# A change to a kernel

A Trainium2 kernel in raw Bass. Each change is traced through the code before it is run; then its result is given, and at the end why.

## The inputs

From the reference program:

~~~python
kernel_name = 'mk_macaron_d2_jaxref_r8_d09a91'
~~~

The reference program's inputs, by name, type and shape:

~~~text
L0_attn_x: float32 [2, 1024, 128]
L0_attn_W_Q: float32 [128, 128]
L0_attn_W_K: float32 [128, 128]
L0_attn_W_V: float32 [128, 128]
L0_attn_W_O: float32 [128, 128]
L0_ffn_Wg: float32 [128, 8]
L0_ffn_W_in: float32 [8, 128, 512]
L0_ffn_W_out: float32 [8, 256, 128]
L1_attn_ln1_g: float32 [128]
L1_attn_ln1_b: float32 [128]
L1_attn_in_W: float32 [128, 256]
L1_attn_in_b: float32 [256]
L1_attn_dw_W: float32 [128, 1, 3]
L1_attn_dw_b: float32 [128]
L1_attn_dt_W: float32 [128, 128]
L1_attn_dt_b: float32 [128]
L1_attn_b_W: float32 [128, 128]
L1_attn_b_b: float32 [128]
L1_attn_c_W: float32 [128, 128]
L1_attn_c_b: float32 [128]
L1_attn_a_log: float32 [128]
L1_attn_d_skip: float32 [128]
L1_attn_out_W: float32 [128, 128]
L1_attn_out_b: float32 [128]
L1_attn_ln2_g: float32 [128]
L1_attn_ln2_b: float32 [128]
L1_attn_f1_W: float32 [128, 256]
L1_attn_f1_b: float32 [256]
L1_attn_f2_W: float32 [256, 128]
L1_attn_f2_b: float32 [128]
L1_ffn_w_ln1: float32 [128]
L1_ffn_Wq: float32 [128, 1024]
L1_ffn_Wkva: float32 [128, 48]
L1_ffn_Wkvb: float32 [16, 512]
L1_ffn_Wo: float32 [1024, 128]
L1_ffn_w_ln2: float32 [128]
L1_ffn_Wgate: float32 [128, 8]
L1_ffn_expert_bias: float32 [8]
L1_ffn_Wg: float32 [8, 128, 64]
L1_ffn_Wu: float32 [8, 128, 64]
L1_ffn_Wd: float32 [8, 64, 128]
L1_ffn_sWg: float32 [1, 128, 64]
L1_ffn_sWu: float32 [1, 128, 64]
L1_ffn_sWd: float32 [1, 64, 128]
~~~

## The kernel

This version passes the check below. Parts that the changes do not touch are left out, as marked.

~~~python
import functools
from contextlib import ExitStack
import numpy as np
import concourse.bass as bass
from concourse import mybir
F32 = mybir.dt.float32
F16 = mybir.dt.float16
BF16 = mybir.dt.bfloat16
ALU = mybir.AluOpType
ACT = mybir.ActivationFunctionType
AX = mybir.AxisListType
P = 128
B, S, D = 2, 1024, 128
# ... lines 14 to 17 left out
H = 16
QUAD = 4
NQ = H // QUAD
NN = B * NQ
KT = S // P
HD0 = D // H
# ... lines 24 to 26 left out
ROPE, NOPE, LAT = 32, 32, 16
# ... lines 28 to 34 left out
def diagonal_steps(base, both):
    return ([((p, base, 0, 512),) for p in range(2)]
            + [((p, base + 1, 0, 384), (p, base + 3, 384, 128)) for p in range(2)]
            + [((0, base + 2, 0, 256), (1, base + 2, 256, 256))])
SCORES = tuple(tuple([((p, kt, 0, 512),) for kt in range(4 * ph) for p in range(2)] + diagonal_steps(4 * ph, ph))
               for ph in range(2))
def unit_steps(ph):
    q = 4 * ph
    return tuple([tuple((p, q + i, q + i, 1, i * P, 0) for i in range(4)) for p in range(2)]
                 + [((p, q + 1, q, 1, 0, 1), (p, q + 3, q, 3, P, 1)) for p in range(2)]
                 + [tuple((p, q + 2, q, 2, 256 * p, 1) for p in range(2))]
                 + [((p, i, 0, 4, 0, 2),) for i in range(4, 4 * ph + 4) if ph for p in range(2)])
UNITS = (unit_steps(0), unit_steps(1))
def group_of_step(ph, i):
    return min(i // 2, len(SCORES[ph]) // 2)
NGRP = tuple(len(x) // 2 + 1 for x in SCORES)
def group_pieces(ph, g):
    return [(kt, off if g < NGRP[ph] - 1 else 0, w) for p, kt, off, w in SCORES[ph][2 * g] if p == 0]
def masked(ph, g):
    return g >= NGRP[ph] - 3
NG = sum(NGRP)
NPR = 4
# ... lines 57 to 63 stand in the diff
            "lath": 1.02, "latl": 1.22, "rot": 7.6, "ffl": 0.6, "ffe": 0.6, "ffm": 1.3}
    LAND = {"crow": 2.2, "send": 2.5, "put": 3.0, "kput": 2.5}
    def __init__(self, latent):
        self.latent = latent
        self.needs, self.streams, self.frees = {}, {}, {}
        self.build()
        self.simulate()
    def add(self, eng, stream, task, *needs):
        self.needs[task] = [x for x in needs if x is not None]
        self.streams.setdefault((eng, stream), []).append(task)
        return task
    def build(self):
        lat, add = self.latent, self.add
        if lat:
            self.prologue_latent()
        else:
            self.prologue_plain()
        for n in range(NN):
            b = n // NQ
            for ph in range(2):
                for i in range(len(UNITS[ph])):
                    u = add("PE", "un", ("un", n, ph, i), ("put", n), ("kput", b) if lat else None)
                    r = add("DVE", "red", ("red", n, ph, i), u)
                    self.frees[u] = [r]
                add("DVE", "m4", ("m4", n, ph), r, ("turn", n - 1, ph) if n else None)
                tn = add("PE", "turn", ("turn", n, ph), ("m4", n, ph))
                self.frees[tn] = [add("DVE", "ct", ("ct", n, ph), tn, ("crow", n - 1, ph) if n else None)]
                add("SP", "crow", ("crow", n, ph), ("ct", n, ph))
                for i in range(len(SCORES[ph])):
                    g = group_of_step(ph, i)
                    old = self.group_before(group(n, ph, g) - NPR)
                    s = add("PE", "sc", ("sc", n, ph, i), ("crow", n, ph))
                    extra = None
                    if lat and n == 0 and ph == 0 and g in (1, 2):
                        extra = ("ffm", 2 * g - 1)
                    x = add("ACT", "exp", ("exp", n, ph, i), s, ("pv",) + old if old else None, extra)
                    self.frees[s] = [x]
                    if i % 2 == 0 and i + 1 < len(SCORES[ph]):
                        continue
                    need = [x]
                    if g == 0:
                        need += [self.phase_before(n, ph, "ev"), ("vc", 0) if lat else ("vs", n)]
                    add("PE", "pv", ("pv", n, ph, g), *need)
# ... lines 107 to 114 stand in the diff
                self.frees[s] = [add("DVE", "add", ("add", n, ph), s, ("ffm", 3) if lat else None)]
            if not lat:
                add("POOL", "vs", ("vs", n), ("vc", b), ("pv", n - 2, 1, NGRP[1] - 1) if n >= 2 else None)
    def prologue_plain(self):
        add = self.add
        for b in range(B):
            for w in range(2):
                q = add("PE", "pre", ("qk", b, w))
                h = add("ACT", "pre", ("qkh", b, w), q)
                self.frees[q] = [h, add("DVE", "pre", ("qkl", b, w), h)]
            v = add("PE", "pre", ("val", b))
            self.frees[v] = [add("ACT", "pre", ("vc", b), v)]
            add("SP", "put", ("send", b), ("qkl", b, 1))
            for m in range(b * NQ, b * NQ + NQ):
                add("SP", "put", ("put", m), ("send", b), ("put", m - 2) if m >= 2 else None)
    def prologue_latent(self):
        add = self.add
# ... lines 132 to 134 left out
        add("DVE", "pre", ("xql", 0), ("xqh", 0))
        add("DVE", "pre", ("xql", 1), ("xqh", 1))
        add("DVE", "pre", ("wql", 0), ("wqh", 0))
        for b in range(B):
            q = add("PE", "pre", ("key", b))
            m = add("DVE", "pre", ("km", b), q)
            h = add("ACT", "pre", ("kh", b), q)
            lo = add("DVE", "pre", ("kl", b), h)
            self.frees[q] = [m, lo]
            r = add("POOL", "pre", ("krot", b), m)
            add("SP", "kput", ("kput", b), r, lo)
            if not b:
                v = add("PE", "pre", ("val", 0))
                self.frees[v] = [add("ACT", "pre", ("vc", 0), v)]
                for t in (2, 3):
                    add("ACT", "pre", ("xqh", t))
                    add("POOL", "pre", ("xql", t), ("xqh", t))
# ... lines 152 to 155 left out
        for m in range(NN):
            bt = []
            for kind in range(3):
                q = add("PE", "bld", ("bld", m, kind), ("xql", 1 if m < NQ else 3), ("wql", 0))
                if kind < 2:
                    bt.append(add("DVE", "bt", ("bt", m, kind), q, ("rot", m - 1) if m else None))
                    self.frees[q] = [bt[-1]]
                else:
                    h = add("ACT", "lath", ("lath", m), q, ("send", m - 1) if m else None)
                    self.frees[q] = [add("DVE", "latl", ("latl", m), h)]
            add("POOL" if m else "DVE", "rot", ("rot", m), bt[-1], ("send", m - 1) if m else None)
            add("SP", "put", ("send", m), ("rot", m), ("latl", m), ("put", m - 2) if m >= 2 else None)
            add("SP", "put", ("put", m), ("send", m), ("sc", m - 4, 1, len(SCORES[1]) - 1) if m >= 4 else None)
    @staticmethod
    def group_before(g):
# ... lines 171 to 173 left out
        return (n, 0, g) if g < NGRP[0] else (n, 1, g - NGRP[0])
    @staticmethod
    def phase_before(n, ph, kind):
        return (kind, n, 0) if ph else (kind, n - 1, 1) if n else None
    def cost(self, task):
        kind = task[0]
        if kind in ("sc", "exp"):
# ... lines 181 to 186 left out
        if kind == "pv":
            return sum(x[2] for x in group_pieces(*task[2:4])) * 0.0017
        if kind in ("un", "red"):
# ... lines 190 to 195 left out
        if kind == "val" and self.latent:
            return 1.2
        if kind == "vc" and self.latent:
            return 0.4
        if task == ("rot", 0):
            return 3.6
        return self.COST[kind]
    MODE = {"sc": 1, "un": 1, "pv": 2}
    def priority(self, eng, task, t):
        kind = task[0]
        if eng == "PE":
# ... lines 207 to 213 left out
            elif kind == "un":
                if units >= 2 or lead > 4:
                    return None
                v = (1.9 if lead <= 2 else 2.1) + units
            elif kind == "pv":
                g = group(*task[1:])
                e = self.at["exp"]
                ahead = group(e[1], e[2], group_of_step(e[2], e[3])) - g
                v = 2.5 if ahead >= 3 else 3.5
            elif kind == "bld":
                m = task[1] - self.at["un"][1]
                if m > 2:
                    return None
                v = 1.8 if m <= 1 else 3.2
# ... lines 228 to 241 stand in the diff
    def simulate(self):
        engines = ("PE", "ACT", "DVE", "POOL", "SP")
        self.order = {e: [] for e in engines}
        self.pair, self.owner_before = {}, {}
        self.held, self.last_owner = {}, {}
        self.at = {"un": ("un", 0, 0, 0), "sc": ("sc", 0, 0, 0), "exp": ("exp", 0, 0, 0)}
        self.mode = 0
        heads = {s: 0 for s in self.streams}
        free = {e: 0.0 for e in engines}
        seen, self.start = {}, {}
        left = len(self.needs)
        t = 0.0
        while left:
            for s in ("pair0", "pair1", "pair2", "misc"):
                own = self.held.get(s)
                if own and all(seen.get(x, 1e9) + 0.1 <= t for x in self.frees[own]):
                    del self.held[s]
            for e in engines:
                if free[e] > t:
                    continue
                best = None
                for s, h in heads.items():
                    if s[0] != e or h == len(self.streams[s]):
                        continue
                    task = self.streams[s][h]
                    if any(seen.get(x, 1e9) > t for x in self.needs[task]):
# ... lines 268 to 274 stand in the diff
                    v = self.priority(e, task, t)
                    if v is not None and (best is None or v < best[0]):
                        best = (v, s, task, room)
                if best is None:
                    continue
                _, s, task, room = best
                heads[s] += 1
                left -= 1
                c = self.cost(task)
                if e == "PE":
                    m = self.MODE.get(task[0], 3)
                    c += 0.1 * (m != self.mode)
                    self.mode = m
                if room:
                    r = min(room, key=lambda x: seen.get(self.frees[self.last_owner[x]][-1], 0)
                            if x in self.last_owner else -1.0)
                    self.owner_before[task] = self.last_owner.get(r)
                    self.pair[task] = int(r[4:]) if r != "misc" else None
# ... lines 293 to 298 left out
                seen[task] = t + c + self.LAND.get(task[0], 0.2 if e == "PE" else 0.1)
# ... lines 300 to 311 left out
def build_program(nc, a, out):
    with ExitStack() as ctx:
        def sb(name, shape, dt=F32):
            return ctx.enter_context(nc.sbuf_tensor(name, shape, dt))
        def sem(name):
            return ctx.enter_context(nc.semaphore(name))
# ... lines 318 to 322 left out
        PR = sb("PR", [P, NPR, QUAD, TT])
        VS = sb("VS", [P, 2, KT, QUAD, 32])
        OS = sb("OS", [P, S])
        ON = sb("ON", [P, S])
        RX = sb("RX", [P, S])
# ... lines 328 to 349 left out
        wo0 = sb("wo0", [P, NQ, P])
        wo1 = sb("wo1", [P, NQ, P])
        w_lat = sb("w_lat", [P, NQ, P])
        wq0 = sb("wq0", [P, 3, P])
        w_rt0 = sb("w_rt0", [P, E])
        brow = sb("brow", [P, E])
        colp = sb("colp", [P, 20])
        wqn = HLw[0:32, 0:2048].rearrange("p (h m) -> p h m", h=H)
        wkb = HLw[0:32, 2048:2560].rearrange("p (h m) -> p h m", h=H)
        won = [x[0:32, :].rearrange("p (h m) -> p h m", h=H // 2) for x in (OS, ON)]
        mean_w = sb("mean_w", [P, P])
        identf = sb("identf", [P, P])
        idA = sb("idA", [P, 2, P], BF16)
        maskA = sb("maskA", [P, 2, P], BF16)
        maskB = sb("maskB", [P, 2, P], BF16)
# ... lines 365 to 372 stand in the diff
        M4 = sb("M4", [P, 2, 16])
        CT = sb("CT", [16, 2, P], F16)
        rt = PRf[:, 5120:7680].rearrange("p (n c) -> p n c", n=10)
        ohb = sb("ohb", [P, 256], BF16)
        gT = sb("gT", [P, P])
        def pr_part(o, n):
            return PRf[:, o:o + n]
        NSQ = pr_part(0, 2048).rearrange("p (a t) -> p a t", a=NT)
        NRS = pr_part(2048, 4096).rearrange("p (a b t) -> p a b t", a=NT, b=2)
        GB = pr_part(0, 8192).rearrange("p (a e t) -> p a e t", a=2, e=E)
        GE0 = HLw[:, 0:1536].rearrange("p (a t) -> p a t", a=3)
        HF = HLw[:, 1536:4096].rearrange("p (a t) -> p a t", a=NHF)
        XH, XL = (YA[:, :].bitcast(F16)[:, i * T:(i + 1) * T] for i in range(2))
        QSh = QS[:, :, :].rearrange("p h s -> p (h s)")
        WIH, WIL = (QSh[:, i * 4096:(i + 1) * 4096].rearrange("p (e f) -> p e f", e=E) for i in range(2))
# ... lines 388 to 409 left out
        ps = [ctx.enter_context(nc.psum_tensor(f"ps{i}", [P, 2, TT], F32)) for i in range(4)]
        def bank(i):
            return ps[i // 2][:, i % 2, :]
        OUT, MISC = ps[3][:, 0, :], ps[3][:, 1, :]
        gate_d = nc.dram_tensor("gates", (4, E, T), F32, kind="Internal").ap()
        qk_d = nc.dram_tensor("qk", (B, 2, H, 24, S), F16, kind="Internal").ap()
        q_d = nc.dram_tensor("q", (2, 2, QUAD, 64, S), F16, kind="Internal").ap()
# ... lines 417 to 420 left out
        s_const = sem("s_const")
# ... lines 422 to 428 left out
        s_y1 = sem("s_y1")
        s_rpe, s_rdv, s_rac = sem("s_rpe"), sem("s_rdv"), sem("s_rac")
        s_gw = sem("s_gw")
        s_xh, s_xl = sem("s_xh"), sem("s_xl")
        s_wh, s_wlo = sem("s_wh"), sem("s_wlo")
        s_gg = sem("s_gg")
        s_hf = sem("s_hf")
        s_gb = [sem(f"s_gb{g}") for g in range(4)]
        s_ag, s_ge, s_out = sem("s_ag"), sem("s_ge"), sem("s_out")
        s_hg = sem("s_hg")
        s_zero = sem("s_zero")
        s_cdma = sem("s_cdma")
        s_sc = sem("s_sc")
        s_un = sem("s_un")
        s_exp = sem("s_exp")
# ... lines 444 to 450 stand in the diff
        s_proj = sem("s_proj")
        s_add = sem("s_add")
        s_m4 = sem("s_m4")
        s_turn = sem("s_turn")
        s_ct = sem("s_ct")
        s_vs = sem("s_vs")
        s_qk = sem("s_qk")
        s_qkh = sem("s_qkh")
        s_qkl = sem("s_qkl")
        s_val = sem("s_val")
        s_vc = sem("s_vc")
        s_wqh = sem("s_wqh")
        s_wql = sem("s_wql")
        s_xqh = sem("s_xqh")
# ... lines 465 to 470 left out
        s_krot = sem("s_krot")
# ... lines 472 to 504 left out
        def sp_load(sp):
            sp.dma_start(PRf[:, 0:T].rearrange("p (i d) -> p i d", i=NTT),
                         a["x"].rearrange("(i p) d -> p i d", p=P)).then_inc(s_x0, 16)
            loads = [
                (w_rt0[:, :], a["Wg0"]), (wq0[:, :, :], a["Wqkv0"].rearrange("n p m -> p n m")),
                (wo0[:, :, :], a["WoPad0"].rearrange("g p m -> p g m")),
                (brow[:, :], a["expert_bias"].to_broadcast([P, E])), (colp[:, 0:19], a["cols"]), (colw[:, 0:2], a["colw"]),
                (w_inp[:, :, :], a["in_W"].rearrange("p (c m) -> p c m", c=2)),
                (w_dbc[:, 0, :], a["dt_W"]), (w_dbc[:, 1, :], a["b_W"]), (w_dbc[:, 2, :], a["c_W"]),
                (w_outp[:, :], a["out_W"]),
                (w_f1[:, :, :], a["f1_W"].rearrange("p (c m) -> p c m", c=2)),
                (w_f2[:, :, :], a["f2_W"].rearrange("(c p) m -> p c m", p=P)),
            ]
            for dst, src in loads:
                sp.dma_start(dst, src).then_inc(s_w, 16)
            load_moe_weights(sp)
            for dst, src in ((wqn, a["wqn"]), (wkb, a["wkb"]), (won[0], a["won"][:, 0:H // 2]),
                             (won[1], a["won"][:, H // 2:H])):
                sp.dma_start(dst, src).then_inc(s_wc, 16)
        N_WFIRST = 16 * 13
# ... lines 525 to 534 stand in the diff
            ch.up(pool.memset(lessall[:, :], -1.0))
            ch.up(pool.memset(goon[:, :], 1.0))
            ch.wait()
            pool.affine_select(out=identf[:, :], in_=identf[:, :], compare_op=ALU.not_equal, fill=1.0, base=0,
                               pattern=[[-1, P]], channel_multiplier=1).then_inc(s_const, 1)
            for w in range(2):
                rows = slice(64 * w, 64 * w + 64)
                pool.wait_ge(s_const, 3 * w + 1)
                pool.affine_select(out=idA[rows, :, :], in_=idA[rows, :, :], compare_op=ALU.not_equal, fill=1.0,
                                   base=0, pattern=[[64, 2], [-1, P]], channel_multiplier=1).then_inc(s_const, 1)
                pool.affine_select(out=maskA[rows, :, :], in_=maskA[rows, :, :], compare_op=ALU.is_ge, fill=-BIG,
                                   base=0, pattern=[[64, 2], [-1, P]], channel_multiplier=1).then_inc(s_const, 1)
                pool.affine_select(out=maskB[rows, :, :], in_=maskB[rows, :, :], compare_op=ALU.is_ge, fill=-BIG,
                                   base=0, pattern=[[-64, 2], [1, P]], channel_multiplier=-1).then_inc(s_const, 1)
            pool.wait_ge(s_const, 7)
# ... lines 550 to 560 stand in the diff
            for e in range(E):
                ins = pool.memset(desc[:, e:e + 1], float(E - e))
            pool.memset(epsc[:, 0:1], EPS)
            ins = pool.memset(epsc[:, 1:2], EPS * EPS)
            ins.then_inc(s_const, 1)
        def pe_load(pe):
            pe.wait_ge(s_const, N_CONST)
            pe.wait_ge(s_x0, 16)
            for i in range(NTT):
                ins = pe.transpose(bank(i // 4)[:, (i % 4) * P:(i % 4 + 1) * P],
                                   PRf[:, i * P:(i + 1) * P], identf[:, :])
                if i % 4 == 3:
                    ins.then_inc(s_ld, 1)
        def dve_load(dve):
            for t in range(NT):
# ... lines 576 to 613 left out
        def act_norm(act, k, mode, ch):
# ... lines 615 to 621 left out
            for t in range(NT):
                act.wait_ge(s_var, 4 * k + t + 1)
                act.activation(NRS[:, t, w, :], bank(4 + t), ACT.Ln, bias=epsc[:, w:w + 1],
# ... lines 625 to 630 left out
        def act_first_factor(act, ch):
            ch.wait()
            act.preload_act_table_set(LN_EXP)
            for t in range(NT):
                ch.up(act.activation(NRS[:, t, 0, :], NRS[:, t, 0, :], ACT.Ln, bias=epsc[:, 0:1]))
# ... lines 636 to 643 left out
        def pe_router(pe, r, kn, w, cap):
# ... lines 645 to 655 left out
            ins = pe.transpose(bank(3)[:, 0:P], rt[:, 0, 0:P], identf[:, :])
# ... lines 657 to 768 left out
        def moe_schedule(r):
            plan = moe_plan(r)
            per = len(plan)
            each = per // moe_chunks(r)
            rows = []
            for u in range(NT * per):
                t, i = divmod(u, per)
                chunk = i // each + 2
                rows.append((u, t, plan[i], chunk if t == 0 and i % each == 0 and chunk < moe_chunks(r) else None,
# ... lines 778 to 781 left out
        def pool_moe(pool, r):
            base, per = ag_base(r), len(moe_plan(r))
            for u, t, (n, _, gate, _, _), _, _ in moe_schedule(r):
# ... lines 785 to 788 left out
                pool.wait_ge(s_ge, base + u + 1)
                pool.tensor_tensor(GE0[:, u % 3, :], GE0[:, u % 3, :], GB[:, t % 2, gate, :], ALU.mult).then_inc(s_gg, 1)
        def pe_moe(pe, r):
            base, plan = ag_base(r), moe_plan(r)
            per, (xh, xl) = len(plan), moe_parts(r)
# ... lines 794 to 797 left out
            def out_mm(v):
                t, i = divmod(v, per)
                n, _, _, _, down = plan[i]
                pe.wait_ge(s_hf, base + v + 1)
# ... lines 802 to 806 left out
            for u, t, (n, chunk, _, ws, _), _, _ in moe_schedule(r):
# ... lines 808 to 811 left out
                if u >= 3:
                    pe.wait_ge(s_hf, base + u - 2)
# ... lines 814 to 820 left out
        def act_moe(act, r):
            base, plan = ag_base(r), moe_plan(r)
            per, (xh, _) = len(plan), moe_parts(r)
# ... lines 824 to 833 left out
            for u, t, (n, _, _, _, _), chunk, tile in moe_schedule(r):
                act.wait_ge(s_ag, base + u + 1)
                if u >= 3:
                    act.wait_ge(s_hf, base + u - 2)
# ... lines 838 to 843 left out
        def dve_moe(dve, r, ch):
            base, plan = ag_base(r), moe_plan(r)
            per, (xh, xl) = len(plan), moe_parts(r)
# ... lines 847 to 855 left out
            def update(t):
                dve.wait_ge(s_out, base + (t + 1) * per)
# ... lines 858 to 869 left out
            for u, t, (n, _, _, _, _), chunk, tile in moe_schedule(r):
                dve.wait_ge(s_gg, base + u + 1)
                dve.wait_ge(s_ge, base + u + 1)
                if u >= NHF:
                    dve.wait_ge(s_out, base + u - NHF + 1)
# ... lines 875 to 890 left out
        SC0 = float(np.float32(1.0) / np.sqrt(np.float32(HD0)))
# ... lines 892 to 901 left out
        def q_slots(k, n):
            return 2 * n if k == 0 else 4 * (n % 4)
        def hq(ph):
            return slice(ph * TT, (ph + 1) * TT)
        def two(x):
            return x.rearrange("p (h t) -> p h t", t=TT)
        K_A = (PRf[32:64, 6144:7168], OS[32:64, :])
        K_B = (PRf[32:64, 7168:8192], RX[32:64, :])
        def pe_bank_free(pe, c, owner):
            if owner is None:
                return
            kind, args = owner[0], owner[1:]
            if kind == "sc":
                pe.wait_ge(s_exp, c("exp", *args))
            elif kind == "un":
# ... lines 917 to 924 stand in the diff
                pe.wait_ge(s_bt, c("bt", *args))
            elif kind == "bld":
                pe.wait_ge(s_latl, c("latl", args[0]))
            elif kind == "qk":
                pe.wait_ge(s_qkl, c("qkl", *args))
            elif kind == "val":
                pe.wait_ge(s_vc, c("vc", *args))
            else:
                pe.wait_ge(s_km, c("km", *args))
                pe.wait_ge(s_kl, c("kl", *args))
        def pe_unit(pe, k, n, ph, i, pair):
            unit = UNITS[ph][i]
            diag = unit[0][5] == 0
            if diag:
                for half in range(2):
# ... lines 940 to 953 left out
        def pe_scores(pe, k, n, ph, i, pair):
            diag = masked(ph, group_of_step(ph, i))
            for p, kt, off, cols in SCORES[ph][i]:
                sl, b = q_slots(k, n) + p, n // NQ
                terms = [(sl, sl, 1)] if k == 0 else [(b, sl, 1), (2 + b, sl, 0), (b, sl + 2, 0)]
                for j, (ks, qs, crow) in enumerate(terms):
                    for w in range(2):
                        rows = slice(64 * w, 64 * w + CROW + crow)
                        ins = pe.matmul(ps[pair][:, w, off:off + cols], KS[rows, ks, kt * P:(kt + 1) * P],
                                        QS[rows, qs, (ph + 1) * TT - cols:(ph + 1) * TT], start=(j == 0),
                                        stop=(j == len(terms) - 1 and not diag))
                for half in range(2 if diag else 0):
                    for w in range(2):
                        rows = slice(64 * w, 64 * w + 64)
                        ins = pe.matmul(ps[pair][:, w, off:off + P], idA[rows, half, :], maskB[rows, half, :],
                                        start=False, stop=(half == 1))
# ... lines 970 to 976 stand in the diff
                pe.wait_ge(s_wl, N_WL)
            for task in plan.order["PE"]:
                kind, args = task[0], task[1:]
                pair = plan.pair.get(task)
                if task in plan.pair:
                    pe_bank_free(pe, c, plan.owner_before[task])
                if kind == "sc":
                    n, ph, i = args
                    if i == 0:
                        pe.wait_ge(s_crow[ph], crow_value(k, n))
                    pe_scores(pe, k, n, ph, i, pair).then_inc(s_sc, 1)
                elif kind == "un":
                    n, ph, i = args
                    if ph == 0 and i == 0:
                        pe.wait_ge(s_stk[n % 2], stk_value(k, n))
                        if k:
                            pe.wait_ge(s_kdma[n // NQ], 160 * k)
                        elif n == 0:
                            pe.wait_ge(s_zero, ZERO[0])
                            pe.wait_ge(s_cdma, 96)
                    pe_unit(pe, k, n, ph, i, pair).then_inc(s_un, 1)
                elif kind == "pv":
# ... lines 999 to 1007 stand in the diff
                            pe.wait_ge(s_vc, c("vc", 0))
                            pe.wait_ge(s_zero, ZERO[1])
                    buf = group(n, ph, g) % NPR
                    for kt, off, cols in group_pieces(ph, g):
                        for j in range(QUAD):
                            v = VS[:, n % 2, kt, j, :] if k == 0 else V1[:, n // NQ, kt, :]
                            ins = pe.matmul(OUT[32 * j:32 * j + 32, TT - cols:TT], v, PR[:, buf, j, off:off + cols],
                                            start=(g == 0), stop=(g == NGRP[ph] - 1))
                    ins.then_inc(s_pv, 1)
                elif kind == "turn":
# ... lines 1018 to 1027 stand in the diff
                    pe.matmul(MISC, w_o[:, n % NQ, :], ON[:, hq(ph)], start=True, stop=True).then_inc(s_proj, 1)
                elif kind == "qk":
                    b, w = args
                    for h in range(2):
                        ins = pe.matmul(ps[pair][:, h, :], wq0[:, w, :], XN[:, tsl(2 * b + h)], start=True, stop=True)
                    ins.then_inc(s_qk, 1)
                elif kind == "val" and k == 0:
                    b, = args
                    for i in range(KT):
                        ins = pe.matmul(ps[pair][:, i // 4, (i % 4) * P:(i % 4 + 1) * P],
                                        XN[:, (KT * b + i) * P:(KT * b + i + 1) * P], wq0[:, 2, :],
                                        start=True, stop=True)
                    ins.then_inc(s_val, 1)
                elif kind == "val":
                    for i in range(NTT):
                        ins = pe.matmul(ps[pair][:, 0, i * LAT:(i + 1) * LAT], XN[:, i * P:(i + 1) * P],
                                        w_kva[:, 0:LAT], start=True, stop=True)
                    ins.then_inc(s_val, 1)
                elif kind == "key":
# ... lines 1047 to 1050 left out
                else:
                    m, w = args
                    pe.wait_ge(s_wql, k)
                    if m < NQ:
                        pe.wait_ge(s_xqlv, c("xql", 1) - 2 * (k - 1))
# ... lines 1056 to 1064 left out
        def act_attn(act, k, ch):
            plan, c = plan_of(k > 0), counter(k)
# ... lines 1067 to 1071 left out
            for task in plan.order["ACT"]:
                kind, args = task[0], task[1:]
                if kind == "exp":
# ... lines 1075 to 1077 left out
                    pair = plan.pair[("sc", n, ph, i)]
                    act.wait_ge(s_sc, c("sc", n, ph, i))
                    if slot >= NPR:
                        act.wait_ge(s_pv, c("pv", *plan.group_before(slot - NPR)))
                    elif k and slot in (1, 2):
                        act.wait_ge(s_y1, fused + 2 * slot)
                    if i < LASTS[ph]:
                        p = i % 2
                        dst, src = PR[:, slot % NPR, 2 * p:2 * p + 2, :], ps[pair][:, :, :]
                    else:
                        dst = PR[:, slot % NPR, :, 0:256].rearrange("a (p w) t -> a w p t", w=2)
                        src = ps[pair][:, :, :].rearrange("a w (p t) -> a w p t", p=2)
                    act.activation(dst, src, ACT.Exp, scale=0.125 if k else 1.0).then_inc(s_exp, 1)
                elif kind == "ev":
                    n, ph = args
                    act.wait_ge(s_pv, c("pv", n, ph, NGRP[ph] - 1))
                    if n:
                        act.wait_ge(s_on, c("on", n - 1, ph))
                    elif k and ph == 0:
                        act.wait_ge(s_krot, 6 * k)
# ... lines 1098 to 1105 stand in the diff
                    act.activation(RX[:, hq(ph)], RX[:, hq(ph)], ACT.Exp, scale=-1.0).then_inc(s_rx, 1)
                elif kind == "qkh":
                    b, w = args
                    act.wait_ge(s_qk, c("qk", b, w))
                    act.activation(two(HL[:, 2 * w, b * S:(b + 1) * S]), ps[plan.pair[("qk", b, w)]][:, :, :], ACT.Copy,
                                   scale=(SC0, 1.0)[w]).then_inc(s_qkh, 1)
                elif kind == "vc" and k == 0:
                    b, = args
                    act.wait_ge(s_val, c("val", b))
                    act.copy(two(YA[:, b * S:(b + 1) * S]), ps[plan.pair[("val", b)]][:, :, :]).then_inc(s_vc, 1)
                elif kind == "vc":
                    act.wait_ge(s_val, c("val", 0))
                    act.wait_ge(s_zero, ZERO[1])
                    act.copy(V1[:, :, :, 0:LAT], ps[plan.pair[("val", 0)]][:, 0, 0:NTT * LAT]
                             .rearrange("p (b a c) -> p b a c", b=B, c=LAT)).then_inc(s_vc, 1)
# ... lines 1121 to 1127 left out
                elif kind == "kh":
                    b, = args
                    act.wait_ge(s_key, c("key", b))
                    act.copy(two(HL[0:32, b, S:2 * S]), ps[plan.pair[("key", b)]][0:32, :, :]).then_inc(s_kh, 1)
                elif kind == "lath":
# ... lines 1133 to 1136 left out
                    act.activation(two(HL[:, 2, 0:S]), ps[plan.pair[("bld", m, 2)]][:, :, :], ACT.Copy,
                                   scale=1.0 / W_UP).then_inc(s_lath, 1)
                elif kind == "ffl":
                    t, = args
                    act.activation(NRS[:, t, 0, :], NRS[:, t, 0, :], ACT.Ln, bias=epsc[:, 0:1]).then_inc(s_ffl, 1)
# ... lines 1142 to 1145 left out
        def dve_attn(dve, k, ch):
            plan, c = plan_of(k > 0), counter(k)
            if k:
                dve.wait_ge(s_wl, N_WL)
            for task in plan.order["DVE"]:
                kind, args = task[0], task[1:]
                if kind == "red":
                    n, ph, i = args
                    dve.wait_ge(s_un, c("un", n, ph, i))
                    bnk = ps[plan.pair[("un", n, ph, i)]]
# ... lines 1156 to 1163 left out
                    else:
                        for p, qt, _, nk, off, part in unit:
                            ins = dve.tensor_reduce(BM[:, ph, :, p, qt - 4 * ph, part], bnk[:, :, off:off + nk * P],
                                                    AX.X, ALU.max)
                    ins.then_inc(s_red, 1)
                elif kind == "m4":
                    n, ph = args
                    dve.wait_ge(s_red, c("red", n, ph, LASTU[ph]))
                    if n:
                        dve.wait_ge(s_turn, c("turn", n - 1, ph))
                    dve.tensor_reduce(M4[:, ph, :], BM[:, ph, :, :, :, :].rearrange("a w p q i -> a (w p q) i"),
                                      AX.X, ALU.max).then_inc(s_m4, 1)
                elif kind == "ct":
                    n, ph = args
                    dve.wait_ge(s_turn, c("turn", n, ph))
# ... lines 1179 to 1184 stand in the diff
                    if k and n == 0 and ph == 0:
                        dve.wait_ge(s_y1, NT * (FUSED.index(NORM_OF[k]) + 1))
                    x = dest[k][:, tsl(2 * (n // NQ) + ph)]
                    dve.tensor_tensor(x, x, MISC, ALU.add).then_inc(s_add, 1)
                elif kind == "qkl":
                    b, w = args
                    dve.wait_ge(s_qkh, c("qkh", b, w))
                    tok = slice(b * S, (b + 1) * S)
                    dve.scalar_tensor_tensor(out=two(HL[:, 2 * w + 1, tok]), in0=ps[plan.pair[("qk", b, w)]][:, :, :],
                                             scalar=(SC0, 1.0)[w], in1=two(HL[:, 2 * w, tok]), op0=ALU.mult,
                                             op1=ALU.subtract).then_inc(s_qkl, 1)
                elif kind == "xql":
                    t, = args
                    dve.wait_ge(s_xqh, c("xqh", t))
                    dve.tensor_tensor(XQL[:, tsl(t)], XN[:, tsl(t)], XQH[:, tsl(t)], ALU.subtract).then_inc(s_xqlv, 1)
                elif kind == "wql":
# ... lines 1201 to 1207 left out
                elif kind == "km":
                    b, = args
                    dve.wait_ge(s_key, c("key", b))
                    bnk = ps[plan.pair[("key", b)]]
                    dve.tensor_tensor(two(K_A[b]), bnk[32:64, :, :], two(cosT[32:64, :]), ALU.mult)
                    dve.tensor_tensor(two(K_B[b]), bnk[64:96, :, :], two(sinT[64:96, :]), ALU.mult).then_inc(s_km, 1)
                elif kind == "kl":
                    b, = args
                    dve.wait_ge(s_kh, c("kh", b))
                    dve.tensor_tensor(two(HL[0:32, 2 + b, S:2 * S]), ps[plan.pair[("key", b)]][0:32, :, :],
                                      two(HL[0:32, b, S:2 * S]), ALU.subtract).then_inc(s_kl, 1)
                elif kind == "bt":
# ... lines 1220 to 1225 left out
                    dve.scalar_tensor_tensor(out=BT[:, 2 * w:2 * w + 2, :], in0=ps[plan.pair[("bld", m, w)]][:, :, :],
                                             scalar=1.0 / W_UP, in1=two((cosT, sinT)[w]), op0=ALU.mult,
                                             op1=ALU.mult).then_inc(s_bt, 1)
                elif kind == "rot":
                    dve.wait_ge(s_bt, c("bt", 0, 1))
# ... lines 1231 to 1235 left out
                else:
                    m, = args
                    dve.wait_ge(s_lath, c("lath", m))
                    dve.scalar_tensor_tensor(out=two(HL[:, 3, 0:S]), in0=ps[plan.pair[("bld", m, 2)]][:, :, :],
# ... lines 1240 to 1248 left out
        def pool_attn_setup(pool, k):
            if k:
# ... lines 1251 to 1253 left out
                pool.memset(V1[:, :, :, LAT:LAT + 1].rearrange("p b a c -> p (b a) c"), 1.0).then_inc(s_zero, 1)
# ... lines 1255 to 1261 left out
            pool.memset(VS[:, :, :, :, HD0:HD0 + 1].rearrange("p n a j c -> p (n a j) c"), 1.0).then_inc(s_zero, 1)
        def pool_attn(pool, k, ch):
            plan, c = plan_of(k > 0), counter(k)
# ... lines 1265 to 1269 left out
            for place, task in enumerate(plan.order["POOL"]):
                kind, args = task[0], task[1:]
                before = plan.order["POOL"][place - 1] if place else ("start",)
                if before[0] == "krot":
                    pool.wait_ge(s_krot, 6 * (k - 1) + 3 * (before[1] + 1))
                if kind == "on":
                    n, ph = args
                    pool.wait_ge(s_rx, c("rx", n, ph))
                    if n:
                        pool.wait_ge(s_proj, c("proj", n - 1, ph))
                    pool.tensor_tensor(ON[:, hq(ph)], OS[:, hq(ph)], RX[:, hq(ph)], ALU.mult).then_inc(s_on, 1)
                elif kind == "vs":
                    n, = args
                    pool.wait_ge(s_vc, c("vc", n // NQ))
                    if n >= 2:
                        pool.wait_ge(s_pv, c("pv", n - 2, 1, NGRP[1] - 1))
                    src = V0[:, (n // NQ) * KT:(n // NQ + 1) * KT, (n % NQ) * 32:(n % NQ + 1) * 32]
                    pool.tensor_copy(VS[:, n % 2, :, :, 0:HD0],
                                     src.rearrange("p i (j d) -> p i j d", j=QUAD)).then_inc(s_vs, 1)
                elif kind == "xql":
# ... lines 1290 to 1293 left out
                elif kind == "krot":
# ... lines 1295 to 1297 left out
                    pool.wait_ge(s_km, c("km", b))
                    if before[0] == "xql":
# ... lines 1300 to 1302 left out
                    elif before[0] == "rot":
                        pool.wait_ge(s_rot, rot_value(k, before[1]))
                    pool.tensor_tensor(hi, K_A[b], K_B[b], ALU.add).then_inc(s_krot, 1)
                    pool.tensor_tensor(K_A[b], K_A[b], K_B[b], ALU.add).then_inc(s_krot, 1)
                    pool.wait_ge(s_krot, done + 2)
                    pool.tensor_tensor(lo, K_A[b], hi, ALU.subtract).then_inc(s_krot, 1)
                elif kind == "rot":
                    m, = args
                    pool.wait_ge(s_bt, c("bt", m, 1))
# ... lines 1312 to 1327 left out
        def sp_attn(sp, k):
            plan, c = plan_of(k > 0), counter(k)
# ... lines 1330 to 1333 left out
            for task in plan.order["SP"]:
                kind, args = task[0], task[1:]
                if kind == "crow":
                    n, ph = args
                    sp.wait_ge(s_ct, c("ct", n, ph))
                    for w in range(2):
                        for p in range(2):
                            sp.dma_start(QS[64 * w + CROW:64 * w + CROW + 1, q_slots(k, n) + p, hq(ph)],
                                         CT[8 * w + 4 * p:8 * w + 4 * p + 4, ph, :]).then_inc(s_crow[ph], 16)
                elif kind == "send" and k == 0:
                    b, = args
                    sp.wait_ge(s_qkl, c("qkl", b, 1))
# ... lines 1346 to 1359 left out
                elif kind == "send":
# ... lines 1361 to 1365 left out
                    sp.wait_ge(s_latl, c("latl", m))
# ... lines 1367 to 1380 left out
                else:
                    b, = args
                    sp.wait_ge(s_krot, 6 * (k - 1) + 3 * (b + 1))
                    sp.wait_ge(s_kl, c("kl", b))
# ... lines 1385 to 1401 left out
        def pe_comp(pe):
# ... lines 1403 to 1406 left out
            for h in range(H):
                g, j = divmod(h, QUAD)
# ... lines 1409 to 1411 left out
        def act_comp(act):
# ... lines 1413 to 1415 left out
            act.copy(wo1[:, :, :].rearrange("p g m -> p (g m)"), bank(7)).then_inc(s_compd, 1)
# ... lines 1417 to 1443 left out
        def act_scan(act, ch):
# ... lines 1445 to 1465 left out
            for t in range(NT):
                act.activation(DEC[:, tsl(t)], DEC[:, tsl(t)], ACT.Ln, bias=1.0).then_inc(s_sa, 1)
# ... lines 1468 to 1553 left out
        def pe_store(pe):
            pe.wait_ge(s_xup, xup_base["end", 0])
            for i in range(NTT):
                ins = pe.transpose(bank(i // 4)[:, (i % 4) * P:(i % 4 + 1) * P], XT[:, i * P:(i + 1) * P], identf[:, :])
# ... lines 1558 to 1573 left out
        @block.sync
        def _(sp):
            sp_load(sp)
            sp_attn_consts(sp)
            sp_gates(sp, 0, False)
            sp_attn(sp, 0)
            sp.wait_ge(s_xup, 12)
            sp_gates(sp, 1, False)
            sp_last_weights(sp)
            sp_attn(sp, 1)
            sp_gates(sp, 2, True)
            sp_attn(sp, 2)
            sp_gates(sp, 3, True)
            sp_store(sp)
        @block.gpsimd
# ... lines 1589 to 1595 stand in the diff
            pool_moe(pool, 1)
            pool_attn_setup(pool, 1)
            pool_attn(pool, 1, ch)
            pool_moe(pool, 2)
            pool_scan(pool)
            pool_attn(pool, 2, ch)
            pool_moe(pool, 3)
        @block.scalar
        def _(act):
            ch = Chain(act, s_act)
            act.wait_ge(s_const, N_CONST)
            act_norm(act, 0, "plain", ch)
            act_router(act, 0)
            act_comp(act)
            act_moe(act, 0)
# ... lines 1611 to 1660 left out
        def _(dve):
            ch = Chain(dve, s_dve)
            dve_load(dve)
            dve.wait_ge(s_const, N_CONST)
# ... lines 1665 to 1706 left out
def layouts(i):
# ... lines 1708 to 1712 left out
    wo = np.zeros((NQ, QUAD, 32, D), f)
    wo[:, :, 0:HD0, :] = g["L0_attn_W_O"].T.reshape(NQ, QUAD, HD0, D)
# ... lines 1715 to 1730 left out
    d["w_kva"] = np.concatenate([kva[:, :LAT], pad, kva[:, LAT:],
                                 kva[:, LAT:].reshape(D, ROPE // 2, 2)[..., ::-1].reshape(D, ROPE)], axis=1)
    d["wqn"] = wq[:, :, :NOPE].transpose(2, 1, 0)
    kb = np.zeros((NOPE, H, 32), f)
    kb[:, :, :LAT] = g["L1_ffn_Wkvb"].reshape(LAT, H, NOPE).transpose(2, 1, 0)
# ... lines 1736 to 1753 left out
~~~

## The check

Each version is built for the chip and then run in the instruction-level simulator with its race detector on. The run must end, and the outputs must be finite and agree with the reference within bounds. A version can fail by a data race, a semaphore race, a deadlock, NaN or inf, wrong values, a read of memory that it has not written, or a refusal by the build. The simulator fills memory that was never written with NaN and refuses most reads of bytes that still belong to an earlier tile.

## Change 1, to the kernel above

~~~diff
--- before.py
+++ after.py
@@ -57,7 +57,7 @@
 def group(n, ph, g):
     return n * NG + ph * NGRP[0] + g
 class Plan:
-    COST = {"turn": 0.2, "sel": 0.95, "proj": 0.95, "ev": 0.6, "ln": 0.6, "rx": 0.6, "m4": 0.25, "ct": 0.25,
+    COST = {"turn": 0.2, "den": 0.69, "proj": 0.95, "ev": 0.6, "ln": 0.6, "rx": 0.6, "m4": 0.25, "ct": 0.25,
             "add": 0.69, "on": 1.3, "crow": 1.6, "qk": 1.75, "qkh": 1.02, "qkl": 1.22, "val": 1.9,
             "vc": 1.02, "vs": 0.5, "send": 2.4, "put": 1.6, "xqh": 0.6, "xql": 0.69, "wqh": 1.8, "wql": 2.1,
             "key": 1.75, "km": 2.5, "kh": 1.02, "kl": 1.22, "krot": 7.6, "kput": 4.0, "bld": 1.35, "bt": 1.22,
@@ -107,8 +107,8 @@
                 last = ("pv", n, ph, NGRP[ph] - 1)
                 add("ACT", "ev", ("ev", n, ph), last, ("on", n - 1, ph) if n else None,
                     ("krot", 1) if lat and n == 0 and ph == 0 else None)
-                s = add("PE", "sel", ("sel", n, ph), ("ev", n, ph))
-                self.frees[s] = [add("ACT", "ln", ("ln", n, ph), s)]
+                s = add("DVE", "den", ("den", n, ph), ("ev", n, ph))
+                add("ACT", "ln", ("ln", n, ph), s)
                 add("ACT", "rx", ("rx", n, ph), ("ln", n, ph))
                 add("POOL", "on", ("on", n, ph), ("rx", n, ph), ("proj", n - 1, ph) if n else None)
                 s = add("PE", "proj", ("proj", n, ph), ("on", n, ph))
@@ -228,14 +228,14 @@
                 if sum(1 for x in self.held.values() if x[0] == "bld") >= (2 if task[1] == 0 else 1):
                     return None
             else:
-                v = {"turn": 0, "qk": 1, "key": 1, "val": 1.9, "sel": 2.6, "proj": 2.7}[kind]
+                v = {"turn": 0, "qk": 1, "key": 1, "val": 1.9, "proj": 2.7}[kind]
                 if task == ("key", 1) and self.at["un"][2] == 0:
                     return None
             if self.mode == self.MODE.get(kind, 3):
                 v -= 0.4
             return v
         order = {"ACT": ("xqh", "qkh", "wqh", "kh", "ev", "lath", "vc", "ln", "exp", "rx", "ffl", "ffe"),
-                 "DVE": ("ct", "m4", "xql", "qkl", "wql", "bt", "rot", "km", "latl", "kl", "add", "red"),
+                 "DVE": ("ct", "m4", "den", "xql", "qkl", "wql", "bt", "rot", "km", "latl", "kl", "add", "red"),
                  "POOL": ("vs", "krot", "xql", "rot", "on", "ffm"),
                  "SP": ("crow", "kput", "send", "put")}[eng]
         return order.index(kind)
@@ -268,7 +268,7 @@
                         continue
                     room = None
                     if task in self.frees:
-                        kinds = ("misc",) if task[0] in ("turn", "sel", "proj") else ("pair0", "pair1", "pair2")
+                        kinds = ("misc",) if task[0] in ("turn", "proj") else ("pair0", "pair1", "pair2")
                         room = [x for x in kinds if x not in self.held]
                         if not room:
                             continue
@@ -365,8 +365,6 @@
         lessall = sb("lessall", [P, P], BF16)
         goon = sb("goon", [P, 256])
         onesb = sb("onesb", [P, P], BF16)
-        sel0 = sb("sel0", [P, P])
-        sel1 = sb("sel1", [P, P])
         desc = sb("desc", [P, E])
         epsc = sb("epsc", [P, 5])
         BM = sb("BM", [P, 2, 2, 2, 4, 3])
@@ -444,7 +442,7 @@
         s_red = sem("s_red")
         s_pv = sem("s_pv")
         s_ev = sem("s_ev")
-        s_sel = sem("s_sel")
+        s_den = sem("s_den")
         s_ln = sem("s_ln")
         s_rx = sem("s_rx")
         s_on = sem("s_on")
@@ -525,10 +523,10 @@
         def load_moe_weights(sp):
             sp.dma_start(w_in, a["W_in"].rearrange("e p f -> p e f")).then_inc(s_wm, 16)
             sp.dma_start(w_out, a["W_out"].rearrange("e (c p) o -> p e c o", p=P)).then_inc(s_wm, 16)
-        N_CONST = 15
+        N_CONST = 13
         def pool_const(pool):
             ch = Chain(pool, s_pool)
-            for m in (identf, sel0, sel1):
+            for m in (identf,):
                 ch.up(pool.memset(m[:, :], 0.0))
             for m in (idA, maskA, maskB):
                 ch.up(pool.memset(m[:, :, :], 0.0))
@@ -550,11 +548,6 @@
             pool.affine_select(out=lessall[:, :], in_=lessall[:, :], compare_op=ALU.is_ge, fill=0.0, base=0,
                                pattern=[[-1, P]], channel_multiplier=1).then_inc(s_const, 1)
             pool.memset(goon[:, :].rearrange("p (e b) -> p e b", e=E)[:, :, 0:1], 0.0).then_inc(s_const, 1)
-            for m, r in ((sel0, HD0), (sel1, LAT)):
-                pool.affine_select(out=m[:, :].rearrange("p (j c) -> p j c", j=QUAD),
-                                   in_=m[:, :].rearrange("p (j c) -> p j c", j=QUAD),
-                                   compare_op=ALU.not_equal, fill=1.0, base=-r,
-                                   pattern=[[-32, QUAD], [0, 32]], channel_multiplier=1).then_inc(s_const, 1)
             pool.memset(onesb[:, :], 1.0).then_inc(s_const, 1)
             pool.memset(mean_w[:, :], 1.0 / D).then_inc(s_const, 1)
             pool.memset(BM[:, :, :, :, :, :].rearrange("p a b c d e -> p (a b c d e)"), -3e38).then_inc(s_const, 1)
@@ -917,8 +910,6 @@
                 pe.wait_ge(s_red, c("red", *args))
             elif kind == "turn":
                 pe.wait_ge(s_ct, c("ct", *args))
-            elif kind == "sel":
-                pe.wait_ge(s_ln, c("ln", *args))
             elif kind == "proj":
                 pe.wait_ge(s_add, c("add", *args))
             elif kind == "bld" and args[1] < 2:
@@ -970,7 +961,7 @@
             return ins
         def pe_attn(pe, k, kn):
             plan, c = plan_of(k > 0), counter(k)
-            w_o, sel_w = (wo1, sel1) if k else (wo0, sel0)
+            w_o = wo1 if k else wo0
             pe.wait_ge(s_xn, 4 * (kn + 1))
             pe.wait_ge(s_w, N_WFIRST)
             if k:
@@ -999,9 +990,8 @@
                     n, ph, g = args
                     pe.wait_ge(s_exp, c("exp", n, ph, min(2 * g + 1, LASTS[ph])))
                     if g == 0:
-                        old = plan.phase_before(n, ph, "ev")
-                        if old:
-                            pe.wait_ge(s_ev, c(*old))
+                        if n or ph:
+                            pe.wait_ge(s_ev, c(*plan.phase_before(n, ph, "ev")))
                         if k == 0:
                             pe.wait_ge(s_vs, c("vs", n))
                         else:
@@ -1018,10 +1008,6 @@
                     n, ph = args
                     pe.wait_ge(s_m4, c("m4", n, ph))
                     pe.transpose(MISC[0:16, 0:P], M4[:, ph, :], identf[:, :]).then_inc(s_turn, 1)
-                elif kind == "sel":
-                    n, ph = args
-                    pe.wait_ge(s_ev, c("ev", n, ph))
-                    pe.matmul(MISC, sel_w[:, :], OS[:, hq(ph)], start=True, stop=True).then_inc(s_sel, 1)
                 elif kind == "proj":
                     n, ph = args
                     pe.wait_ge(s_on, c("on", n, ph))
@@ -1098,8 +1084,8 @@
                     act.copy(OS[:, hq(ph)], OUT).then_inc(s_ev, 1)
                 elif kind == "ln":
                     n, ph = args
-                    act.wait_ge(s_sel, c("sel", n, ph))
-                    act.activation(RX[:, hq(ph)], MISC, ACT.Ln).then_inc(s_ln, 1)
+                    act.wait_ge(s_den, c("den", n, ph))
+                    act.activation(RX[:, hq(ph)], RX[:, hq(ph)], ACT.Ln).then_inc(s_ln, 1)
                 elif kind == "rx":
                     n, ph = args
                     act.wait_ge(s_ln, c("ln", n, ph))
@@ -1179,6 +1165,10 @@
                     if n or k:
                         dve.wait_ge(s_crow[ph], crow_value(k, n - 1))
                     dve.tensor_copy(CT[:, ph, :], MISC[0:16, 0:P]).then_inc(s_ct, 1)
+                elif kind == "den":
+                    n, ph = args
+                    dve.wait_ge(s_ev, c("ev", n, ph))
+                    dve.stream_shuffle(RX[:, hq(ph)], OS[:, hq(ph)], [LAT if k else HD0] * 32).then_inc(s_den, 1)
                 elif kind == "add":
                     n, ph = args
                     dve.wait_ge(s_proj, c("proj", n, ph))
@@ -1589,7 +1579,7 @@
         def _(pool):
             pool_const(pool)
             ch = Chain(pool, s_pool)
-            ch.n = 8
+            ch.n = 6
             pool_attn_setup(pool, 0)
             pool_moe(pool, 0)
             pool_attn(pool, 0, ch)
~~~

### Trace

1. Hunks in order.
 - `COST`: "sel" becomes "den" at 0.69.
 - `build`: PE task sel becomes DVE task den with need `("ev", n, ph)`; ln needs den and frees no PSUM slot.
 - `priority`: sel leaves the PE table, den enters the DVE list.
 - `simulate`: the misc slot serves turn and proj only.
 - SBUF: `sel0` and `sel1`, [128,128] F32 each, removed.
 - Semaphore `s_sel` becomes `s_den`.
 - `N_CONST` 15 to 13; the memset loop covers `identf` only; two `affine_select`s go.
 - `pe_bank_free` loses its sel branch; `pe_attn` loses `sel_w` and the sel matmul; the pv wait is rewritten.
 - ACT ln reads `RX` instead of `MISC`.
 - DVE gains a `stream_shuffle` from `OS` to `RX`.
 - `ch.n` 8 to 6.

2. Constants: does `s_const` still reach its total? identf gives 1; two trips of three selects (idA, maskA, maskB) give 7, so `pool.wait_ge(s_const, 3 * w + 1)` asks 1 and 4, then `wait_ge(s_const, 7)`. After that: lessall 8, goon 9, onesb 10, mean_w 11, BM 12, final `ins.then_inc` 13. The old list had two more, 15. `N_CONST = 13` is exact, so no consumer hangs and none leaves early.

3. Chain on `s_pool`: the `ch.up` calls are identf (1), idA, maskA, maskB (4), lessall and goon (6). Before, sel0 and sel1 made 8. The second Chain starts from `ch.n = 6`, the value actually reached. It agrees.

4. What does the shuffle compute? The old matrix, with `base=-r`, `pattern=[[-32, QUAD], [0, 32]]`, `channel_multiplier=1`, put 1.0 where p - 32j = r. Output partition 32j+c therefore received row 32j+r of `OS`. The new mask `[LAT if k else HD0] * 32` has 32 entries, 8 for k=0 (HD0 = 128/16) and 16 for k>0. Within each 32-partition quadrant, every output takes partition 8 or 16: sources 8, 40, 72, 104 or 16, 48, 80, 112. Middle trip j=2, k=0: old row 64+8=72, new 72. Those rows hold the sums from the ones columns, `VS[..., HD0:HD0 + 1]` and `V1[..., LAT:LAT + 1]`, and pv writes `OUT[32 * j:32 * j + 32, ...]`. The values match the old selection, without passing through a matmul.

5. Is the operand legal? `OS` and `RX` are F32 SBUF tensors [128, 1024]; `hq(ph)` takes 512 columns, starting at partition 0 on both sides. The Trainium skill's VectorE page lists STREAM_SHUFFLE among Vector operations and its 32-way permute among the front-end modes. Its GPSIMD page ties free any-quadrant routing to at most 32 active partitions, but this mask stays inside each quadrant. The call's positional order is destination, source, as in the kernel's other Vector copies; its signature is not shown. One tensor input means the two-input quadrant hang does not arise.

6. Who writes `OS` before den reads it? `act.copy(OS[:, hq(ph)], OUT).then_inc(s_ev, 1)` covers all 128 partitions, and den has `dve.wait_ge(s_ev, c("ev", n, ph))`. Read after write is ordered. Can ev(n+1, ph) overwrite `OS` during den(n, ph)? ev waits `s_on` for (n, ph); on waits `s_rx`, rx waits `s_ln`, ln waits `s_den`. The chain reaches den's completion.

7. Can den(n, ph) overwrite `RX` while Pool still multiplies from it? The reader is on(n-1, ph). Previously ACT wrote `RX` behind its own wait; now another engine writes. ev(n, ph) carries `act.wait_ge(s_on, c("on", n - 1, ph))` before its copy, and den waits for that ev. Example n=4, ph=1: on(3,1) completes, ev(4,1) runs, den(4,1) writes. The order survives the move across engines.

8. `RX` also holds `K_B[1]`, `RX[32:64, :]`, in the latent runs. km(1) writes it on DVE and krot(1) reads it on Pool. Does den(0, 0) come too early? ev(0, 0) has `act.wait_ge(s_krot, 6 * k)`, the full three increments for each of two b, and den(0,0) follows ev(0,0). den(0,1) waits for ev(0,1), issued on ACT after that wait. At the start of a run, the preceding run's on(7, ph) had to finish for its proj and add; the following norm is reached through that add. No overlap is found.

9. In-place `RX` on ACT: ln waits `s_den`, writes, then increments `s_ln`; rx waits `s_ln` and raises `s_rx`; on waits `s_rx`. Each step has a completion semaphore. All of `RX[:, hq(ph)]` is written by den before ln reads it.

10. PSUM bank `MISC`: after the change its owners are turn and proj. `pe_bank_free` waits `s_ct` for turn and `s_add` for proj, and `self.frees` of those are ct and add, both DVE. ln no longer touches the bank, so dropping its `s_ln` wait on PE loses nothing: no PE write needs ln now.

11. The removed sel also carried `pe.wait_ge(s_ev, ...)`. Does pv need it? For g=0 the new text waits on `plan.phase_before(n, ph, "ev")` when `n or ph`; phase_before returns None only at n=0, ph=0. (n=0, ph=1) gives ev(0,0); (3,0) gives ev(2,1). The guard is the same as the old one.

12. Could den block DVE for ever? Its one wait is its one need, so the simulated plan places it only after ev has completed there, and ACT's ev has its needs registered: last pv, on, krot. Every PE wait on a freed slot still names a task in `frees`. A plan grown from task completions stays acyclic. The counts come from `counter(k)`, whose lines are left out; den is added to `plan.order["DVE"]` like other kinds. It precedes `else` in `dve_attn` as its own branch, so no fall-through to latl.

13. The retimed plan: can new DVE orders break implicit cases, such as Pool's `before` tests around krot? den starts only after ev(0,0), and in the latent plan that needs krot(1), so krot's neighbours precede any den. Space only falls, by 1 KiB per partition.

14. Forecast: the riskiest new access is DVE's write of `RX` against Pool's on(n-1, ph) and against `K_B[1]`; ev's waits on `s_on` and `s_krot`, inherited through `s_ev`, close both. Residual doubt lies in the shuffle's builder form and the unseen counter. No printed line leads to a failure; a pass is expected.

Verdict before the run: it passes the check (chance of passing: 88 in 100).

### Result

The version passed the check. It also gave the right result on a Trainium2 chip.

## Why change 1 passed

A near version failed with a data race:

~~~text
PsumBankConflict: PSUM bank conflict (core 0): Activation READ(ps3) and the earlier DVE READ(ps3) both use PSUM bank 6, partitions 0-31, and nothing orders them: the earlier instruction is DVE instruction #158 and engine Activation is only synchronized with DVE instructions through #153.
Prior Instruction I-16307 : DVE StreamShuffle wait:S[s_pv]>=3 out=[dt.float32@RX_set:[[1024, 128], [1, 512]]] in=[dt.float32@ps3_set:[[1024, 128], [1, 512]]] mask=(8, 8, 8, 8, 8, 8, 8, 8, 8, 8, 8, 8, 8, 8, 8, 8, 8, 8, 8, 8, 8, 8, 8, 8, 8, 8, 8, 8, 8, 8, 8, 8)  update:S[s_den]++1
[cut]
~~~

From that version to this one:

~~~diff
--- before.py
+++ after.py
@@ -103,11 +103,10 @@
                     need = [x]
                     if g == 0:
-                        need += [self.phase_before(n, ph, "ev"), self.phase_before(n, ph, "den"),
-                                 ("vc", 0) if lat else ("vs", n)]
+                        need += [self.phase_before(n, ph, "ev"), ("vc", 0) if lat else ("vs", n)]
                     add("PE", "pv", ("pv", n, ph, g), *need)
                 last = ("pv", n, ph, NGRP[ph] - 1)
                 add("ACT", "ev", ("ev", n, ph), last, ("on", n - 1, ph) if n else None,
                     ("krot", 1) if lat and n == 0 and ph == 0 else None)
-                s = add("DVE", "den", ("den", n, ph), last, ("on", n - 1, ph) if n else None)
+                s = add("DVE", "den", ("den", n, ph), ("ev", n, ph))
                 add("ACT", "ln", ("ln", n, ph), s)
                 add("ACT", "rx", ("rx", n, ph), ("ln", n, ph))
@@ -994,5 +993,4 @@
                         if n or ph:
                             pe.wait_ge(s_ev, c(*plan.phase_before(n, ph, "ev")))
-                            pe.wait_ge(s_den, c(*plan.phase_before(n, ph, "den")))
                         if k == 0:
                             pe.wait_ge(s_vs, c("vs", n))
@@ -1170,10 +1168,6 @@
                 elif kind == "den":
                     n, ph = args
-                    dve.wait_ge(s_pv, c("pv", n, ph, NGRP[ph] - 1))
-                    if n:
-                        dve.wait_ge(s_on, c("on", n - 1, ph))
-                    elif k and ph == 0:
-                        dve.wait_ge(s_krot, 6 * k)
-                    dve.stream_shuffle(RX[:, hq(ph)], OUT, [LAT if k else HD0] * 32).then_inc(s_den, 1)
+                    dve.wait_ge(s_ev, c("ev", n, ph))
+                    dve.stream_shuffle(RX[:, hq(ph)], OS[:, hq(ph)], [LAT if k else HD0] * 32).then_inc(s_den, 1)
                 elif kind == "add":
                     n, ph = args
~~~

The change moves the denominator broadcast from a PE matmul plus ACT's PSUM read to a DVE `stream_shuffle`. It could most easily have broken at the shuffle's source. Here the shuffle reads `OS[:, hq(ph)]`, the SBUF copy, behind `dve.wait_ge(s_ev, c("ev", n, ph))`, so den never touches the bank of `OUT`; in the printed attention code ACT's `act.copy(OS[:, hq(ph)], OUT)` is the only reader of `OUT`.

The near version shuffled straight from `OUT`, waiting on `s_pv`, as ev does. Nothing ordered the two engines, and the message names ACT's read of `ps3` against the DVE StreamShuffle, bank 6, `OUT = ps[3][:, 0, :]`. That ACT's read is the ev copy is likely; its instruction is cut. The deciding rule, in the message and on the Trainium skill's PSUM page, is that two engines may not be in one bank and quadrant unordered, reads against reads included.

The same wait carries ev's `s_on` and `s_krot` waits to the write of `RX`, which the near version had to spell out. pv's wait on `s_ev` alone then suffices to reuse `OUT`.

The trace in hindsight. The forecast was right. Steps 6 to 8 decided it: `s_ev` orders the read of `OS` and carries `s_on` and `s_krot` to the write of `RX`. Step 10 covers `MISC`; no step says that den's source in `OS` keeps DVE off bank 6, the risk the near run shows, though step 1 names the shuffle's source and step 6 quotes the copy to `OS` and the wait on `s_ev`.

Recounted: 13 increments of `s_const`, six chain steps, rows 8, 40, 72, 104 and 16, 48, 80, 112, and 1 KiB per partition saved all agree.

Step 13's reason reaches only the Pool tasks before each krot; the task after one is covered by the wait under `if before[0] == "krot":`, whatever the order. Step 12 rested on the left-out `counter`, and step 8 on an unprinted stretch between runs; step 5 left the call's signature open. The simulator pass settles the signature and the counter; the chip's right result supports the in-quadrant mask.

To carry over. When a broadcast or copy of a PSUM result moves to another engine, check whether it reads the bank or an SBUF copy: two engines reading one bank and quadrant need an order between them, even though neither writes.
